# A change to a kernel

A Trainium2 kernel in Tile. Each change is traced through the code before it is run; then its result is given, and at the end why.

## The inputs

From the reference program:

~~~python
kernel_name = 'mk_sandwich_d1_jaxref_r4_b2c2d7'
_drawn_inputs = setup_inputs
def setup_inputs(seed: int=0):
    np.random.seed(seed)
    _w = jnp.asarray
    def _L0_attn_setup():
        import jax, jax.numpy as jnp
        import numpy as np
        import math
        B, T, D = (4, 1024, 512)
        H = 16
        HD = D // H
        L = 64
        K_TOP = 4
        key = jax.random.key(seed)
        ks = jax.random.split(key, 10)
        lim = 1.0 / math.sqrt(D)
        u = lambda k, shape: jax.random.uniform(k, shape, jnp.float32, -lim, lim)
        return {'hidden_states': jax.random.normal(ks[0], (B, T, D), jnp.float32), 'Wq': u(ks[1], (D, D)), 'bq': u(ks[2], (D,)), 'Wk': u(ks[3], (D, D)), 'bk': u(ks[4], (D,)), 'Wv': u(ks[5], (D, D)), 'bv': u(ks[6], (D,)), 'Wo': u(ks[7], (D, D)), 'bo': u(ks[8], (D,)), 'latent_keys': jax.random.normal(ks[9], (L, D), jnp.float32) * 0.1}
    _L0_attn_in = _L0_attn_setup()
    def _L0_ffn_setup():
        import jax, jax.numpy as jnp
        import numpy as np
        D_MODEL = 512
        D_EXPERT = 2048
        EPS = 1e-08
        def ternary_quant(w):
            scale = jnp.mean(jnp.abs(w)) + EPS
            q = jnp.clip(jnp.round(w / scale), -1.0, 1.0) * scale
            return w + jax.lax.stop_gradient(q - w)
        key = jax.random.key(seed)
        k_x, k_up, k_gate, k_down = jax.random.split(key, 4)
        std_in = 1.0 / np.sqrt(D_MODEL)
        std_exp = 1.0 / np.sqrt(D_EXPERT)
        return {'x': jax.random.normal(k_x, (4, 512, D_MODEL), dtype=jnp.float32), 'W_up': jax.random.normal(k_up, (D_EXPERT, D_MODEL), dtype=jnp.float32) * std_in, 'W_gate': jax.random.normal(k_gate, (D_EXPERT, D_MODEL), dtype=jnp.float32) * std_in, 'W_down': jax.random.normal(k_down, (D_MODEL, D_EXPERT), dtype=jnp.float32) * std_exp}
    _L0_ffn_in = _L0_ffn_setup()
    _d = {'L0_attn_hidden_states': _L0_attn_in['hidden_states'], 'L0_attn_Wq': _L0_attn_in['Wq'], 'L0_attn_bq': _L0_attn_in['bq'], 'L0_attn_Wk': _L0_attn_in['Wk'], 'L0_attn_bk': _L0_attn_in['bk'], 'L0_attn_Wv': _L0_attn_in['Wv'], 'L0_attn_bv': _L0_attn_in['bv'], 'L0_attn_Wo': _L0_attn_in['Wo'], 'L0_attn_bo': _L0_attn_in['bo'], 'L0_attn_latent_keys': _L0_attn_in['latent_keys'], 'L0_ffn_W_up': _L0_ffn_in['W_up'], 'L0_ffn_W_gate': _L0_ffn_in['W_gate'], 'L0_ffn_W_down': _L0_ffn_in['W_down']}
    _x0 = _d['L0_attn_hidden_states']
    _d['L0_attn_hidden_states'] = jax.random.normal(jax.random.fold_in(jax.random.key(seed), 1), (2, 2048, 512), dtype=_x0.dtype)
    del _x0
    return _d
def setup_inputs(seed=0):
    import zlib
    import numpy as np
    out = dict(_drawn_inputs(seed))
    spreads = {}
    factors = {'L0_attn_bq': 3.303}
    for name, (base, spread) in spreads.items():
        noise = np.random.default_rng([zlib.crc32(name.encode()), seed]).standard_normal(out[name].shape)
        drawn = base * np.exp(spread * noise) if base else spread * noise
        out[name] = jnp.asarray(drawn.astype(out[name].dtype))
    for name, factor in factors.items():
        out[name] = (out[name] * factor).astype(out[name].dtype)
    return out
~~~

## The kernel

This version passes the check below. Lines that stand in the diff are not repeated here, as marked.

~~~python
import math
from contextlib import ExitStack
import concourse.bass as bass
import concourse.tile as tile
from concourse import mybir
from concourse.masks import make_identity
from concourse._compat import with_exitstack
F32 = mybir.dt.float32
F32R = mybir.dt.float32r
AF = mybir.ActivationFunctionType
ALU = mybir.AluOpType
AX = mybir.AxisListType
P = 128
H = 16
HD = 32
L = 64
K_TOP = 4
LN_EPS = 1e-5
QUANT_EPS = 1e-8
MAGIC = 1.5 * 2.0**23
PAD = -3.0e38
TAKEN = -3.2e38
@with_exitstack
def latent_attention_ternary_glu(
    ctx: ExitStack,
    tc: tile.TileContext,
    x_in: bass.AP,
    wqT: bass.AP,
    wvT: bass.AP,
    woT: bass.AP,
    bqv: bass.AP,
    bo: bass.AP,
    latk: bass.AP,
    latv: bass.AP,
    wuT: bass.AP,
    wgT: bass.AP,
    wdT: bass.AP,
    out: bass.AP,
):
    nc = tc.nc
    NT, D = x_in.shape
    E = wuT.shape[1]
    DC = D // P
    EC = E // P
    TB = 512
    TT = TB // P
# ... lines 47 to 70 stand in the diff
    bqv_sb = wpool.tile([P, 2, DC], F32, name="bqv_sb")
    bo_sb = wpool.tile([P, D], F32, name="bo_sb")
    lk = wpool.tile([P, DC, 2 * L], F32, name="lk")
    lv = wpool.tile([P, H // 2, HP], F32, name="lv")
    nc.sync.dma_start(out=wq, in_=wqT.rearrange("(c p) n -> p c n", p=P))
    nc.sync.dma_start(out=lk, in_=latk)
    nc.sync.dma_start(out=bqv_sb, in_=bqv)
    nc.sync.dma_start(out=wv, in_=wvT.rearrange("(c p) n -> p c n", p=P))
# ... lines 79 to 104 stand in the diff
    nc.gpsimd.memset(ones, 1.0)
    minus_half = wpool.tile([P, TT], F32, name="minus_half")
    nc.gpsimd.memset(minus_half, -0.5)
    minus_magic = wpool.tile([P, 1], F32, name="minus_magic")
# ... lines 109 to 124 stand in the diff
        nc.vector.tensor_scalar(sc, total, 1.0 / (P * DC * CH), QUANT_EPS, ALU.mult, ALU.add)
# ... lines 126 to 196 stand in the diff
                    nc.tensor.matmul(
                        pls[pr][:, t * P : (t + 1) * P],
# ... lines 199 to 370 stand in the diff
    from concourse.bass_utils import run_bass_kernel_spmd
    a = {k.removeprefix("L0_attn_").removeprefix("L0_ffn_"): np.asarray(v) for k, v in inputs.items()}
    x = a["hidden_states"]
    B, T, D = x.shape
    lat = a["latent_keys"].reshape(L, H, HD)
    latk = np.zeros((P, D // P, 2 * L), lat.dtype)
    latv = np.zeros((P, H // 2, 2 * HD), lat.dtype)
    for h in range(H):
        c, j = divmod(h, P // HD)
        i = h % 2
        latk[j * HD : (j + 1) * HD, c, i * L : (i + 1) * L] = lat[:, h, :].T
        latv[i * L : (i + 1) * L, h // 2, i * HD : (i + 1) * HD] = lat[:, h, :]
    arrays = {
        "x": x.reshape(B * T, D),
        "wqT": a["Wq"].T,
        "wvT": a["Wv"].T,
        "woT": a["Wo"].T,
        "bqv": np.stack([a["bq"].reshape(-1, P).T, a["bv"].reshape(-1, P).T], axis=1),
        "bo": a["bo"].reshape(1, D),
        "latk": latk,
        "latv": latv,
        "wuT": a["W_up"].T,
        "wgT": a["W_gate"].T,
        "wdT": a["W_down"].T,
    }
    arrays = {f"in_{k}": np.ascontiguousarray(v) for k, v in arrays.items()}
    nc = bacc.Bacc("TRN2", target_bir_lowering=False, num_devices=1, dynamic_dma_scratch_size=1024)
    args = [
        nc.dram_tensor(k, v.shape, mybir.dt.from_np(v.dtype), kind="ExternalInput").ap()
        for k, v in arrays.items()
    ]
    args.append(nc.dram_tensor("out_x", (B * T, D), F32, kind="ExternalOutput").ap())
    with tile.TileContext(nc) as tc:
        latent_attention_ternary_glu(tc, *args)
    r = run_bass_kernel_spmd(nc, [arrays], core_ids=[0])
    return r.results[0]["out_x"].reshape(B, T, D)
~~~

## The check

Each version is built for the chip and then run in the instruction-level simulator with its race detector on. The run must end, and the outputs must be finite and agree with the reference within bounds. A version can fail by a data race, a semaphore race, a deadlock, NaN or inf, wrong values, a read of memory that it has not written, or a refusal by the build. The simulator fills memory that was never written with NaN and refuses most reads of bytes that still belong to an earlier tile. Tile gives a tile its slot at its first write; tiles of one tag take their slots in the order in which the code first writes them, while other ready work may be reordered; a deadlock over slots is found when the kernel is built. The race detector takes semaphore waits and drains, with what follows from them, as order. Queue order serves between TensorE's matmuls and transposes, except in the row-tile case below; on another engine it does not order a compute instruction's write after an earlier compute instruction's read, whatever the distance. It also counts as data races, when nothing orders them, two engines on one PSUM bank and 32-partition quadrant, reads included; two matmuls from different row tiles of one tiling mode into one bank and quadrant; and two Pool instructions in which different Q7 cores both read or both write the same 16 partitions, the cores being counted from each operand's start partition. A wait on an engine's compute instruction covers its earlier compute instructions. Most reads of SBUF or PSUM bytes last written under another tensor's name are refused, padding included.

## Change 1, to the kernel above

~~~diff
--- before.py
+++ after.py
@@ -47,24 +47,28 @@
     NB = NT // TB
     G = 2 * TT
     HP = P // 2
-    LW = L + K_TOP
     wpool = ctx.enter_context(tc.tile_pool(name="weights", bufs=1))
     work = ctx.enter_context(tc.tile_pool(name="work", bufs=2))
     small = ctx.enter_context(tc.tile_pool(name="small", bufs=4))
     ps_at = ctx.enter_context(tc.tile_pool(name="ps_at", bufs=2, space=bass.MemoryType.PSUM))
     ps_up = ctx.enter_context(tc.tile_pool(name="ps_up", bufs=1, space=bass.MemoryType.PSUM))
     ps_acc = ctx.enter_context(tc.tile_pool(name="ps_acc", bufs=TT, space=bass.MemoryType.PSUM))
+    ctx.enter_context(tc.manual_schedule())
     def at_psum(name):
         return ps_at.tile([P, 512], F32, tag="at", name=name)
+    def acc_psum(name):
+        return ps_acc.tile([P, D], F32, tag="acc", name=name)
+    def transposed(which, b, name, dtype):
+        return work.tile([P, DC, TB], dtype, tag=f"{which}{b % 2}", name=name, bufs=1)
+    x_tiles = {}
     def load_x(b):
-        tiles = []
+        x_tiles[b] = []
         for t in range(TT):
-            xt = work.tile([P, D], F32, tag="x", name=f"x_{b}_{t}", bufs=8)
+            xt = work.tile([P, D], F32, tag="x", name=f"x_{b}_{t}", bufs=3 * TT)
             r = b * TB + t * P
             nc.sync.dma_start(out=xt, in_=x_in[r : r + P, :])
-            tiles.append(xt)
-        return tiles
-    x_tiles = {0: load_x(0)}
+            x_tiles[b].append(xt)
+    load_x(0)
     wq = wpool.tile([P, DC, D], F32, name="wq")
     wv = wpool.tile([P, DC, D], F32, name="wv")
     wo = wpool.tile([P, DC, D], F32, name="wo")
@@ -79,26 +83,27 @@
     nc.sync.dma_start(out=lv, in_=latv)
     nc.sync.dma_start(out=bo_sb, in_=bo.to_broadcast([P, D]))
     CH = E
+    hT_0 = transposed("X", 0, "hT_0", F32)
+    attnT_0 = transposed("Y", 0, "attnT_0", F32)
     raw = {"u": [], "g": [], "d": []}
-    for c in range(DC):
-        w = wpool.tile([P, CH], F32, tag="chunk", name=f"raw_u_{c}", bufs=3 * DC)
-        nc.sync.dma_start(out=w, in_=wuT[c * P : (c + 1) * P, :])
-        raw["u"].append(w)
-    for c in range(DC):
-        w = wpool.tile([P, CH], F32, tag="chunk", name=f"raw_g_{c}", bufs=3 * DC)
-        nc.sync.dma_start(out=w, in_=wgT[c * P : (c + 1) * P, :])
-        raw["g"].append(w)
+    for n, src in (("u", wuT), ("g", wgT)):
+        for c in range(DC):
+            w = wpool.tile([P, CH], F32, tag="chunk", name=f"raw_{n}_{c}", bufs=3 * DC)
+            nc.sync.dma_start(out=w, in_=src[c * P : (c + 1) * P, :])
+            raw[n].append(w)
     nc.sync.dma_start(out=wo, in_=woT.rearrange("(c p) n -> p c n", p=P))
     for c in range(DC):
         if c < DC - 1:
             w = wpool.tile([P, CH], F32, tag="chunk", name=f"raw_d_{c}", bufs=3 * DC)
         else:
-            w = work.tile([P, CH], F32, tag="hT", name=f"raw_d_{c}", bufs=4)
+            w = work.tile([P, CH], F32, tag="Y1", name=f"raw_d_{c}", bufs=1)
         nc.sync.dma_start(
             out=w.rearrange("p (c n) -> p c n", n=D),
             in_=wdT[c * E // 4 : (c + 1) * E // 4, :].rearrange("(c p) n -> p c n", p=P),
         )
         raw["d"].append(w)
+    junk = work.tile([P, CH], F32, tag="X1", name="junk", bufs=1)
+    load_x(1)
     ident = wpool.tile([P, P], F32, name="ident")
     make_identity(nc, ident)
     ones = wpool.tile([P, P], F32, name="ones")
@@ -109,16 +114,13 @@
     nc.gpsimd.memset(minus_magic, -MAGIC)
     tern = {"u": [], "g": [], "d": []}
     scales = {}
-    def ternary(n):
-        chunks = raw[n]
-        part = small.tile([P, DC], F32, tag="wpart", name=f"part_{n}")
-        for c, w in enumerate(chunks):
-            nc.vector.tensor_reduce(
-                part[:, c : c + 1], w, AX.X, ALU.add, apply_absolute_value=True
-            )
-            yield
+    inverses = {}
+    sums = {n: wpool.tile([P, DC], F32, name=f"sums_{n}") for n in raw}
+    def sum_abs(n, c):
+        nc.scalar.activation(junk, raw[n][c], AF.Abs, accum_out=sums[n][:, c : c + 1])
+    def scale(n):
         tot = at_psum(f"tot_{n}")
-        nc.tensor.matmul(tot[:, :DC], lhsT=ones, rhs=part, start=True, stop=True)
+        nc.tensor.matmul(tot[:, :DC], lhsT=ones, rhs=sums[n], start=True, stop=True)
         total = small.tile([P, 1], F32, tag="wtotal", name=f"total_{n}")
         nc.vector.tensor_reduce(total, tot[:, :DC], AX.X, ALU.add)
         sc = wpool.tile([P, 1], F32, name=f"scale_{n}")
@@ -126,71 +128,82 @@
         scales[n] = sc
         inv = wpool.tile([P, 1], F32, name=f"inv_{n}")
         nc.vector.reciprocal(inv, sc)
-        for c, w in enumerate(chunks):
-            nc.vector.tensor_scalar(w, w, inv, MAGIC, ALU.mult, ALU.add)
-            q = wpool.tile([P, CH], F32R, tag="chunk", name=f"tern_{n}_{c}", bufs=3 * DC)
-            nc.scalar.activation(q, w, AF.Sign, bias=minus_magic)
-            tern[n].append(q)
-            yield
-    def ln_stats(srcs, name, scale=None):
-        n = len(srcs)
-        mv = small.tile([P, n, 2], F32, tag="mv", name=f"mv_{name}")
-        for i, s in enumerate(srcs):
-            st = small.tile([P, 6], F32, tag="st", name=f"st_{name}_{i}")
-            nc.vector.bn_stats(st, s)
-            nc.vector.bn_aggr(mv[:, i, :], st)
-        rs = small.tile([P, n], F32, tag="rs", name=f"rs_{name}")
-        square = 1.0 if scale is None else scale[1]
-        nc.gpsimd.tensor_scalar(rs, mv[:, :, 1], square, LN_EPS, ALU.mult, ALU.add)
-        nc.gpsimd.tensor_tensor(rs, rs, minus_half[:, :n], ALU.pow)
-        if scale is not None:
-            nc.gpsimd.tensor_scalar(rs, rs, scale[0], 0.0, ALU.mult, ALU.add)
-        return mv, rs
-    def ln_apply(dst, src, mv, rs, i):
-        nc.vector.tensor_scalar(
-            dst, src, mv[:, i, 0:1], rs[:, i : i + 1], ALU.subtract, ALU.mult
-        )
-    def ln_transposed(srcs, name, split):
-        mv, rs = ln_stats(srcs, name)
-        hT = work.tile([P, DC, TB], F32R if split else F32, tag="hT", name=f"hT_{name}", bufs=4)
-        lT = work.tile([P, DC, TB], F32R, tag="hT", name=f"lT_{name}", bufs=4) if split else None
-        for t in range(TT):
-            h = work.tile([P, D], F32, tag="row", name=f"h_{name}_{t}", bufs=3)
-            ln_apply(h, srcs[t], mv, rs, t)
-            pt = at_psum(f"pt_{name}_{t}")
-            for c in range(DC):
-                nc.tensor.transpose(pt[:, c * P : (c + 1) * P], h[:, c * P : (c + 1) * P], ident)
-            dst = hT[:, :, t * P : (t + 1) * P]
-            src = pt.rearrange("p (c k) -> p c k", k=P)
-            if split:
+        inverses[n] = inv
+    def rounded(n, c, engine):
+        w = raw[n][c]
+        engine.tensor_scalar(w, w, inverses[n], MAGIC, ALU.mult, ALU.add)
+    def sign(n, c):
+        q = wpool.tile([P, CH], F32R, tag="chunk", name=f"tern_{n}_{c}", bufs=3 * DC)
+        nc.scalar.activation(q, raw[n][c], AF.Sign, bias=minus_magic)
+        tern[n].append(q)
+    class Norm:
+        def __init__(self, name):
+            self.name = name
+            self.mv = small.tile([P, TT, 2], F32, tag="mv", name=f"mv_{name}")
+            self.rs = small.tile([P, TT], F32, tag="rs", name=f"rs_{name}")
+        def stats(self, t, src):
+            st = small.tile([P, 6], F32, tag="st", name=f"st_{self.name}_{t}")
+            nc.vector.bn_stats(st, src)
+            nc.vector.bn_aggr(self.mv[:, t, :], st)
+        def rstd(self, lo, hi, scale=None):
+            rs = self.rs[:, lo:hi]
+            square = 1.0 if scale is None else scale[1]
+            nc.gpsimd.tensor_scalar(rs, self.mv[:, lo:hi, 1], square, LN_EPS, ALU.mult, ALU.add)
+            nc.gpsimd.tensor_tensor(rs, rs, minus_half[:, : hi - lo], ALU.pow)
+            if scale is not None:
+                nc.gpsimd.tensor_scalar(rs, rs, scale[0], 0.0, ALU.mult, ALU.add)
+        def apply(self, dst, src, t):
+            nc.vector.tensor_scalar(
+                dst, src, self.mv[:, t, 0:1], self.rs[:, t : t + 1], ALU.subtract, ALU.mult
+            )
+    def row(name):
+        return work.tile([P, D], F32, tag="row", name=name, bufs=4)
+    def transpose_row(h, name):
+        pt = at_psum(f"pt_{name}")
+        for c in range(DC):
+            nc.tensor.transpose(pt[:, c * P : (c + 1) * P], h[:, c * P : (c + 1) * P], ident)
+        return pt.rearrange("p (c k) -> p c k", k=P)
+    class Attention:
+        def __init__(self, b, hT=None, attnT=None):
+            self.b = b
+            self.x = x_tiles[b]
+            self.hT = hT
+            self.attnT = attnT
+            self.norm_a = Norm(f"a{b}")
+            self.norm_o = Norm(f"o{b}")
+            self.norm_f = Norm(f"f{b}")
+            self.rows = {}
+            self.qT, self.w, self.top, self.m8, self.left, self.wT, self.pv = ({} for _ in range(7))
+            self.po = {}
+        def a_stats(self, t):
+            self.norm_a.stats(t, self.x[t])
+        def a_rstd(self, lo, hi):
+            self.norm_a.rstd(lo, hi)
+        def a_apply(self, t):
+            self.rows["a", t] = row(f"h_a{self.b}_{t}")
+            self.norm_a.apply(self.rows["a", t], self.x[t], t)
+        def a_trans(self, t, engine=None):
+            if self.hT is None:
+                self.hT = transposed("X", self.b, f"hT_{self.b}", F32)
+            src = transpose_row(self.rows.pop(("a", t)), f"a{self.b}_{t}")
+            dst = self.hT[:, :, t * P : (t + 1) * P]
+            if engine is nc.vector:
+                nc.vector.tensor_copy(dst, src)
+            else:
                 nc.scalar.copy(dst, src)
-                nc.vector.tensor_tensor(
-                    lT[:, :, t * P : (t + 1) * P], src, dst.bitcast(F32), ALU.subtract
-                )
-            elif t % 2 == 0:
-                nc.scalar.copy(dst, src)
-            else:
-                nc.vector.tensor_copy(dst, src)
-            if t % 2 == 1:
-                yield
-        return (hT, lT) if split else hT
-    h2T = {}
-    def attention(b):
-        x = x_tiles[b]
-        hT = yield from ln_transposed(x, f"a{b}", False)
-        attnT = work.tile([P, DC, TB], F32, tag="hT", name=f"attnT_{b}", bufs=4)
-        def logits(c):
-            nm = f"{b}_{c}"
+        def q(self, c):
+            nm = f"{self.b}_{c}"
             pq = at_psum(f"pq_{nm}")
             for k in range(DC):
                 nc.tensor.matmul(
-                    pq, lhsT=wq[:, k, c * P : (c + 1) * P], rhs=hT[:, k, :],
+                    pq, lhsT=wq[:, k, c * P : (c + 1) * P], rhs=self.hT[:, k, :],
                     start=(k == 0), stop=(k == DC - 1),
                 )
-            qT = work.tile([P, TB], F32, tag="qT", name=f"qT_{nm}", bufs=2)
-            nc.scalar.activation(qT, pq, AF.Identity, bias=bqv_sb[:, 0, c : c + 1])
-            ws = []
-            pls = [at_psum(f"pl_{nm}_{pr}") for pr in range(2)]
+            self.qT[c] = work.tile([P, TB], F32, tag="qT", name=f"qT_{nm}", bufs=2)
+            nc.scalar.activation(self.qT[c], pq, AF.Identity, bias=bqv_sb[:, 0, c : c + 1])
+        def l(self, c):
+            qT = self.qT.pop(c)
+            pls = [at_psum(f"pl_{self.b}_{c}_{pr}") for pr in range(2)]
             for t in range(TT):
                 for pr in range(2):
                     rows = slice(pr * HP, (pr + 1) * HP)
@@ -199,172 +212,381 @@
                         lhsT=qT[rows, t * P : (t + 1) * P], rhs=lk[rows, c, :],
                         start=True, stop=True, tile_position=(pr * HP, 0),
                     )
-            for hf, pl in enumerate(pls):
-                w = work.tile([P, G, LW], F32, tag="w", name=f"w_{nm}_{hf}", bufs=2)
-                left = work.tile([P, G, LW], F32, tag="left", name=f"left_{nm}_{hf}", bufs=1)
-                m8 = small.tile([P, G, 8], F32, tag="m8", name=f"m8_{nm}_{hf}")
-                ri = small.tile([P, G], F32, tag="ri", name=f"ri_{nm}_{hf}")
-                nc.gpsimd.memset(w[:, :, L:LW], PAD)
+            for pr in range(2):
+                i = 2 * c + pr
+                self.w[i] = work.tile([P, G, L], F32, tag="w", name=f"w_{self.b}_{i}", bufs=4)
                 nc.scalar.activation(
-                    w[:, :, 0:L], pl.rearrange("p (g l) -> p g l", l=L), AF.Copy,
+                    self.w[i], pls[pr].rearrange("p (g l) -> p g l", l=L), AF.Copy,
                     scale=1.0 / math.sqrt(HD),
                 )
-                for g in range(G):
-                    nc.vector.max(m8[:, g, :], w[:, g, 0:L])
-                nc.vector.memset(m8[:, :, K_TOP:8], PAD)
-                for g in range(G):
-                    nc.vector.match_replace(left[:, g, :], m8[:, g, :], w[:, g, :], TAKEN)
-                top = m8[:, :, 0:1]
-                nc.vector.tensor_tensor(
-                    w[:, :, 0:L], w[:, :, 0:L], top.to_broadcast([P, G, L]), ALU.subtract
-                )
-                nc.vector.tensor_tensor(
-                    w[:, :, L:LW], m8[:, :, 0:K_TOP], top.to_broadcast([P, G, K_TOP]),
-                    ALU.subtract,
-                )
-                nc.scalar.activation(w, w, AF.Exp)
-                nc.vector.tensor_reduce(ri, w[:, :, L:LW], AX.X, ALU.add)
-                nc.vector.reciprocal(ri, ri)
-                nc.vector.scalar_tensor_tensor(
-                    w[:, :, 0:L], left[:, :, 0:L], TAKEN, w[:, :, 0:L], ALU.is_equal, ALU.mult
-                )
-                pk = work.tile([P, G, L], F32, tag="pk", name=f"pk_{nm}_{hf}", bufs=4)
-                nc.vector.tensor_tensor(
-                    pk, w[:, :, 0:L],
-                    ri.rearrange("p (g o) -> p g o", o=1).to_broadcast([P, G, L]), ALU.mult,
-                )
-                ws.append(pk)
-            return ws
-        def values(c, ws):
-            nm = f"{b}_{c}"
-            wT = work.tile([P, 2, TB], F32, tag="wT", name=f"wT_{nm}", bufs=1)
+        def m(self, i):
+            m8 = small.tile([P, G, 8], F32, tag="m8", name=f"m8_{self.b}_{i}", bufs=2)
+            self.m8[i] = m8
+            for g in range(G):
+                nc.vector.max(m8[:, g, :], self.w[i][:, g, :])
+            nc.vector.memset(m8[:, :, K_TOP:8], PAD)
+        def r(self, i):
+            w, m8 = self.w[i], self.m8.pop(i)
+            left = work.tile([P, G, L], F32, tag="left", name=f"left_{self.b}_{i}", bufs=1)
+            self.left[i] = left
+            for g in range(G):
+                nc.vector.match_replace(left[:, g, :], m8[:, g, :], w[:, g, :], TAKEN)
+            best = m8[:, :, 0:1]
+            nc.vector.tensor_tensor(w, w, best.to_broadcast([P, G, L]), ALU.subtract)
+            self.top[i] = small.tile([P, G, K_TOP], F32, tag="top", name=f"top_{self.b}_{i}", bufs=2)
+            nc.vector.tensor_tensor(
+                self.top[i], m8[:, :, 0:K_TOP], best.to_broadcast([P, G, K_TOP]), ALU.subtract
+            )
+        def e(self, i):
+            nc.scalar.activation(self.top[i], self.top[i], AF.Exp)
+            nc.scalar.activation(self.w[i], self.w[i], AF.Exp)
+        def n(self, i):
+            w = self.w[i]
+            ri = small.tile([P, G], F32, tag="ri", name=f"ri_{self.b}_{i}")
+            nc.vector.tensor_reduce(ri, self.top.pop(i), AX.X, ALU.add)
+            nc.vector.reciprocal(ri, ri)
+            nc.vector.scalar_tensor_tensor(
+                w, self.left.pop(i), TAKEN, w, ALU.is_equal, ALU.mult
+            )
+            nc.vector.tensor_tensor(
+                w, w, ri.rearrange("p (g o) -> p g o", o=1).to_broadcast([P, G, L]), ALU.mult
+            )
+        def t(self, c):
+            nm = f"{self.b}_{c}"
+            self.wT[c] = work.tile([P, 2, TB], F32, tag="wT", name=f"wT_{nm}", bufs=1)
             for pr in range(2):
+                w = self.w.pop(2 * c + pr)
                 pw = at_psum(f"pw_{nm}_{pr}")
                 for t in range(TT):
                     nc.tensor.transpose(
-                        pw[:, t * P : (t + 1) * P], ws[pr][:, 2 * t : 2 * t + 2, :], ident
+                        pw[:, t * P : (t + 1) * P], w[:, 2 * t : 2 * t + 2, :], ident
                     )
-                if pr == 0:
-                    nc.scalar.copy(wT[:, pr, :], pw)
-                else:
-                    nc.vector.tensor_copy(wT[:, pr, :], pw)
-            pv = at_psum(f"pv_{nm}")
+                nc.scalar.copy(self.wT[c][:, pr, :], pw)
+        def v(self, c):
+            if self.attnT is None:
+                self.attnT = transposed("Y", self.b, f"attnT_{self.b}", F32)
+            self.pv[c] = at_psum(f"pv_{self.b}_{c}")
             for k in range(DC):
                 nc.tensor.matmul(
-                    pv, lhsT=wv[:, k, c * P : (c + 1) * P], rhs=hT[:, k, :],
+                    self.pv[c], lhsT=wv[:, k, c * P : (c + 1) * P], rhs=self.hT[:, k, :],
                     start=(k == 0), stop=False,
                 )
+        def y(self, c):
+            pv, wT = self.pv.pop(c), self.wT.pop(c)
             for pr in range(2):
                 nc.tensor.matmul(
                     pv[pr * HP : (pr + 1) * HP, :], lhsT=lv[:, 2 * c + pr, :], rhs=wT[:, pr, :],
                     start=False, stop=True, tile_position=(0, pr * HP),
                 )
-            nc.vector.tensor_scalar(
-                attnT[:, c, :], pv, bqv_sb[:, 1, c : c + 1], None, ALU.add
+            nc.scalar.activation(
+                self.attnT[:, c, :], pv, AF.Identity, bias=bqv_sb[:, 1, c : c + 1]
             )
-        ws = {0: logits(0)}
-        yield
-        for c in range(1, DC):
-            ws[c] = logits(c)
-            yield
-            values(c - 1, ws.pop(c - 1))
-            yield
-        yield
-        values(DC - 1, ws.pop(DC - 1))
-        yield
-        for hf in range(TT // 2):
-            os = []
-            for t in (2 * hf, 2 * hf + 1):
-                po = at_psum(f"po_{b}_{t}")
-                for c in range(DC):
+        def o(self, t, chunks=range(DC), psum=at_psum):
+            if t not in self.po:
+                self.po[t] = psum(f"po_{self.b}_{t}")
+            for c in chunks:
+                nc.tensor.matmul(
+                    self.po[t], lhsT=self.attnT[:, c, t * P : (t + 1) * P], rhs=wo[:, c, :],
+                    start=(c == 0), stop=(c == DC - 1),
+                )
+        def o_bias(self, t):
+            o = self.rows["o", t] = row(f"o_{self.b}_{t}")
+            nc.vector.tensor_tensor(o, self.po.pop(t), bo_sb, ALU.add)
+            self.norm_o.stats(t, o)
+        def o_rstd(self, lo, hi):
+            self.norm_o.rstd(lo, hi)
+        def o_apply(self, t, engine=nc.gpsimd):
+            o = self.rows.pop(("o", t))
+            self.norm_o.apply(o, o, t)
+            engine.tensor_tensor(self.x[t], self.x[t], o, ALU.add)
+        def f_stats(self, t):
+            self.norm_f.stats(t, self.x[t])
+        def f_rstd(self, lo, hi):
+            self.norm_f.rstd(lo, hi)
+        def f_apply(self, t):
+            self.rows["f", t] = row(f"h_f{self.b}_{t}")
+            self.norm_f.apply(self.rows["f", t], self.x[t], t)
+        def f_alloc(self):
+            self.hi = transposed("X", self.b, f"hT_f{self.b}", F32R)
+            self.lo = transposed("Y", self.b, f"lT_f{self.b}", F32R)
+        def f_trans(self, t):
+            src = transpose_row(self.rows.pop(("f", t)), f"f{self.b}_{t}")
+            dst = self.hi[:, :, t * P : (t + 1) * P]
+            nc.scalar.copy(dst, src)
+            nc.vector.tensor_tensor(
+                self.lo[:, :, t * P : (t + 1) * P], src, dst.bitcast(F32), ALU.subtract
+            )
+    class Experts:
+        def __init__(self, b, parts):
+            self.b = b
+            self.parts = parts
+            self.pu, self.pg, self.h, self.hid = {}, {}, {}, {}
+            self.norm = Norm(f"y{b}")
+        def up(self, n, e):
+            p = ps_up.tile([P, TB], F32, tag=n, name=f"p{n}_{self.b}_{e}")
+            for k in range(DC):
+                for i, part in enumerate(self.parts):
                     nc.tensor.matmul(
-                        po, lhsT=attnT[:, c, t * P : (t + 1) * P], rhs=wo[:, c, :],
-                        start=(c == 0), stop=(c == DC - 1),
+                        p, lhsT=tern[n][k][:, e * P : (e + 1) * P], rhs=part[:, k, :],
+                        start=(k == 0 and i == 0), stop=(k == DC - 1 and i == 1),
                     )
-                o = work.tile([P, D], F32, tag="row", name=f"o_{b}_{t}", bufs=3)
-                nc.vector.tensor_tensor(o, po, bo_sb, ALU.add)
-                os.append(o)
-            mv, rs = ln_stats(os, f"o{b}_{hf}")
-            for i, o in enumerate(os):
-                ln_apply(o, o, mv, rs, i)
-                xt = x[2 * hf + i]
-                nc.gpsimd.tensor_tensor(xt, xt, o, ALU.add)
-            yield
-        h2T[b] = yield from ln_transposed(x, f"f{b}", True)
-    def feed_forward(b, others):
-        parts = h2T.pop(b)
-        acc = [
-            ps_acc.tile([P, D], F32, tag="acc", name=f"acc_{b}_{t}") for t in range(TT)
-        ]
-        def down(e, hid):
+            (self.pu if n == "u" else self.pg)[e] = p
+        def tanh(self, e):
+            self.h[e] = work.tile([P, TB], F32, tag="hid", name=f"h_{self.b}_{e}", bufs=2)
+            nc.scalar.activation(self.h[e], self.pu[e], AF.Tanh, scale=half_u[0])
+        def silu(self, e):
+            nc.vector.scalar_tensor_tensor(
+                self.h[e], self.h[e], 1.0, self.pu.pop(e), ALU.add, ALU.mult
+            )
+        def gate(self, e):
+            nc.vector.tensor_tensor(self.h[e], self.h[e], self.pg.pop(e), ALU.mult)
+        def high(self, e):
+            hi = work.tile([P, TB], F32R, tag="hid_hi", name=f"hi_{self.b}_{e}", bufs=2)
+            nc.scalar.copy(hi, self.h[e])
+            self.hid[e] = [hi]
+        def low(self, e):
+            lo = work.tile([P, TB], F32R, tag="hid_lo", name=f"lo_{self.b}_{e}", bufs=2)
+            nc.vector.tensor_tensor(lo, self.h.pop(e), self.hid[e][0].bitcast(F32), ALU.subtract)
+            self.hid[e].append(lo)
+        def down(self, e):
+            if e == 0:
+                self.acc = [acc_psum(f"acc_{self.b}_{t}") for t in range(TT)]
             wd = tern["d"][e // DC][:, (e % DC) * D : (e % DC + 1) * D]
+            hid = self.hid.pop(e)
             for t in range(TT):
                 for i, part in enumerate(hid):
                     nc.tensor.matmul(
-                        acc[t], lhsT=part[:, t * P : (t + 1) * P], rhs=wd,
+                        self.acc[t], lhsT=part[:, t * P : (t + 1) * P], rhs=wd,
                         start=(e == 0 and i == 0), stop=(e == EC - 1 and i == 1),
                     )
-        before = None
-        for e in range(EC):
-            pu = ps_up.tile([P, TB], F32, tag="up", name=f"pu_{b}_{e}")
-            pg = ps_up.tile([P, TB], F32, tag="gate", name=f"pg_{b}_{e}")
-            for n, p in (("u", pu), ("g", pg)):
-                for k in range(DC):
-                    for i, part in enumerate(parts):
-                        nc.tensor.matmul(
-                            p, lhsT=tern[n][k][:, e * P : (e + 1) * P], rhs=part[:, k, :],
-                            start=(k == 0 and i == 0), stop=(k == DC - 1 and i == 1),
-                        )
-            h = work.tile([P, TB], F32, tag="hid", name=f"h_{b}_{e}", bufs=2)
-            hi = work.tile([P, TB], F32R, tag="hid_hi", name=f"hi_{b}_{e}", bufs=2)
-            lo = work.tile([P, TB], F32R, tag="hid_lo", name=f"lo_{b}_{e}", bufs=2)
-            nc.scalar.activation(h, pu, AF.Tanh, scale=half_u[0])
-            nc.vector.scalar_tensor_tensor(h, h, 1.0, pu, ALU.add, ALU.mult)
-            nc.vector.tensor_tensor(h, h, pg, ALU.mult)
-            nc.scalar.copy(hi, h)
-            nc.vector.tensor_tensor(lo, h, hi.bitcast(F32), ALU.subtract)
-            if before is not None:
-                down(*before)
-            before = (e, (hi, lo))
-            next(others, None)
-        down(*before)
-        x = x_tiles.pop(b)
-        mv, rs = ln_stats(acc, f"y{b}", out_scale)
-        for t in range(TT):
-            y = work.tile([P, D], F32, tag="row", name=f"y_{b}_{t}", bufs=3)
-            ln_apply(y, acc[t], mv, rs, t)
-            nc.gpsimd.tensor_tensor(x[t], x[t], y, ALU.add)
-            r = b * TB + t * P
-            nc.sync.dma_start(out=out[r : r + P, :], in_=x[t])
+        def y_stats(self, t):
+            self.norm.stats(t, self.acc[t])
+        def y_rstd(self, lo, hi):
+            self.norm.rstd(lo, hi, out_scale)
+        def y_out(self, t, engine=nc.gpsimd):
+            x = x_tiles[self.b][t]
+            y = row(f"y_{self.b}_{t}")
+            self.norm.apply(y, self.acc[t], t)
+            engine.tensor_tensor(x, x, y, ALU.add)
+            r = self.b * TB + t * P
+            nc.sync.dma_start(out=out[r : r + P, :], in_=x)
     half_u = []
     out_scale = []
-    def prepare():
-        yield from ternary("u")
-        half = wpool.tile([P, 1], F32, name="half_u")
-        nc.vector.tensor_scalar_mul(half, scales["u"], 0.5)
-        half_u.append(half)
-        yield from ternary("g")
-        yield from ternary("d")
-        first = wpool.tile([P, 1], F32, name="out_scale")
-        square = wpool.tile([P, 1], F32, name="out_square")
-        nc.vector.tensor_scalar(first, half, scales["g"], scales["d"], ALU.mult, ALU.mult)
-        nc.vector.tensor_tensor(square, first, first, ALU.mult)
-        out_scale.extend((first, square))
-    prep = prepare()
-    for _ in attention(0):
-        for _ in range(2):
-            next(prep, None)
-    for _ in prep:
-        pass
+    A = Attention(0, hT_0, attnT_0)
+    for t in range(TT):
+        A.a_stats(t)
+        if t % 2:
+            A.a_rstd(t - 1, t + 1)
+    for t in range(TT):
+        A.a_apply(t)
+        A.a_trans(t, nc.vector if t % 2 else nc.scalar)
+    A.q(0)
+    sum_abs("u", 0)
+    A.l(0)
+    sum_abs("u", 1)
+    A.q(1)
+    A.m(0)
+    A.r(0)
+    A.e(0)
+    sum_abs("u", 2)
+    sum_abs("u", 3)
+    for i in range(8):
+        c = i // 2
+        if i < 7:
+            A.m(i + 1)
+        A.n(i)
+        if i < 7:
+            A.r(i + 1)
+            A.e(i + 1)
+        if i % 2 == 0:
+            if c < DC - 1:
+                A.l(c + 1)
+        else:
+            A.t(c)
+            if c + 2 < DC:
+                A.q(c + 2)
+            A.v(c)
+            A.y(c)
+            for t in range(TT):
+                A.o(t, [c], acc_psum)
+        if i == 0:
+            scale("u")
+            half = wpool.tile([P, 1], F32, name="half_u")
+            nc.vector.tensor_scalar_mul(half, scales["u"], 0.5)
+            half_u.append(half)
+            for k in range(DC):
+                rounded("u", k, nc.gpsimd)
+        elif i == 1:
+            sum_abs("g", 0)
+            sum_abs("g", 1)
+        elif i == 2:
+            sign("u", 0)
+            sum_abs("g", 2)
+        elif i == 3:
+            sum_abs("g", 3)
+            sign("u", 1)
+            scale("g")
+            for k in range(DC):
+                rounded("g", k, nc.gpsimd)
+        elif i == 4:
+            sign("u", 2)
+            sign("u", 3)
+        elif i == 5:
+            sign("g", 0)
+            sign("g", 1)
+        elif i == 6:
+            sign("g", 2)
+            sum_abs("d", 0)
+        else:
+            sign("g", 3)
+            sum_abs("d", 1)
+            sum_abs("d", 2)
+            sum_abs("d", 3)
+    nxt = Attention(1)
+    A.o_bias(0)
+    A.o_bias(1)
+    A.o_rstd(0, 2)
+    A.o_bias(2)
+    A.o_bias(3)
+    A.o_rstd(2, 4)
+    for t in range(TT):
+        nxt.a_stats(t)
+    nxt.a_rstd(0, 4)
+    for t in range(TT):
+        A.o_apply(t, nc.vector if t % 2 else nc.gpsimd)
+    for t in range(TT):
+        A.f_stats(t)
+        if t % 2:
+            A.f_rstd(t - 1, t + 1)
+    A.f_alloc()
+    for t in range(TT):
+        A.f_apply(t)
+    for t in range(TT):
+        A.f_trans(t)
+    scale("d")
+    first = wpool.tile([P, 1], F32, name="out_scale")
+    square = wpool.tile([P, 1], F32, name="out_square")
+    nc.vector.tensor_scalar(first, half, scales["g"], scales["d"], ALU.mult, ALU.mult)
+    nc.vector.tensor_tensor(square, first, first, ALU.mult)
+    out_scale.extend((first, square))
+    for k in range(DC):
+        rounded("d", k, nc.gpsimd)
+    def pieces(A, after):
+        at = {(e, k): [] for e in range(EC) for k in range(4)}
+        def put(e, k, f, *args):
+            at[e, k].append(lambda: f(*args))
+        put(0, 0, A.a_apply, 0)
+        put(0, 0, A.a_apply, 1)
+        put(0, 1, A.a_trans, 0)
+        put(0, 1, A.a_trans, 1)
+        put(0, 1, A.a_apply, 2)
+        put(0, 1, A.a_apply, 3)
+        put(0, 2, A.a_trans, 2)
+        put(0, 2, A.a_trans, 3)
+        put(1, 0, A.q, 0)
+        put(1, 1, A.l, 0)
+        put(2, 0, A.q, 1)
+        put(2, 2, A.l, 1)
+        put(3, 0, A.q, 2)
+        put(4, 0, A.q, 3)
+        put(5, 1, A.l, 2)
+        put(7, 1, A.l, 3)
+        for i in range(8):
+            put(2 + i, 0, A.m, i)
+            put(2 + i, 2, A.r, i)
+            put(3 + i, 3, A.e, i)
+            put(3 + i, 1, A.n, i)
+        for c in range(DC):
+            put(4 + 2 * c, 2, A.t, c)
+            put(5 + 2 * c, 0, A.v, c)
+            put(5 + 2 * c, 0, A.y, c)
+        put(11, 1, A.o, 0)
+        put(11, 2, A.o, 1)
+        put(11, 2, A.o_bias, 0)
+        put(12, 0, A.o, 2)
+        put(12, 0, A.o_bias, 1)
+        put(12, 0, A.o_rstd, 0, 2)
+        put(12, 1, A.o, 3)
+        put(12, 1, A.o_bias, 2)
+        put(12, 2, A.o_apply, 0)
+        put(12, 2, A.o_apply, 1)
+        put(12, 2, A.o_bias, 3)
+        put(12, 2, A.o_rstd, 2, 4)
+        put(13, 0, A.o_apply, 2)
+        put(13, 0, A.o_apply, 3)
+        put(13, 1, A.f_stats, 0)
+        put(13, 1, A.f_stats, 1)
+        put(13, 1, A.f_rstd, 0, 2)
+        put(13, 2, A.f_stats, 2)
+        put(13, 2, A.f_stats, 3)
+        put(13, 2, A.f_rstd, 2, 4)
+        put(14, 0, A.f_apply, 0)
+        put(14, 0, A.f_apply, 1)
+        put(14, 1, A.f_alloc)
+        put(14, 1, A.f_trans, 0)
+        put(14, 1, A.f_trans, 1)
+        put(14, 1, A.f_apply, 2)
+        put(14, 1, A.f_apply, 3)
+        put(15, 0, A.f_trans, 2)
+        put(15, 0, A.f_trans, 3)
+        if after is not None:
+            put(14, 2, after.a_stats, 0)
+            put(14, 2, after.a_stats, 1)
+            put(15, 1, after.a_stats, 2)
+            put(15, 1, after.a_stats, 3)
+            put(15, 1, after.a_rstd, 0, 4)
+        return at
+    prev = None
     for b in range(NB):
-        if b + 1 < NB:
-            x_tiles[b + 1] = load_x(b + 1)
-            others = attention(b + 1)
-        else:
-            others = iter(())
-        feed_forward(b, others)
-        for _ in others:
-            pass
+        if b > 0:
+            A, nxt = nxt, after
+        after = None
+        F = Experts(b, (A.hi, A.lo))
+        at = {}
+        for e in range(EC):
+            if e == 4 and b + 2 < NB:
+                load_x(b + 2)
+            if e == 4:
+                after = Attention(b + 2) if b + 2 < NB else None
+                if b + 1 < NB:
+                    later = pieces(nxt, after)
+                    at.update({k: v for k, v in later.items() if k[0] >= 4})
+            elif e == 0 and b + 1 < NB:
+                at.update({k: v for k, v in pieces(nxt, None).items() if k[0] < 4})
+            def do(k):
+                for f in at.get((e, k), ()):
+                    f()
+            F.up("u", e)
+            do(3)
+            F.tanh(e)
+            do(0)
+            F.silu(e)
+            F.up("g", e)
+            do(1)
+            F.gate(e)
+            F.high(e)
+            if e > 0:
+                F.down(e - 1)
+            elif prev is not None:
+                prev.down(EC - 1)
+            if b == 0 and e < 4:
+                sign("d", e)
+            do(2)
+            if e == 0 and prev is not None:
+                for t in range(TT):
+                    prev.y_stats(t)
+                prev.y_rstd(0, TT)
+            if e == 1 and prev is not None:
+                for t in range(TT):
+                    prev.y_out(t)
+            F.low(e)
+        prev = F
+    prev.down(EC - 1)
+    for t in range(TT):
+        prev.y_stats(t)
+        prev.y_rstd(t, t + 1)
+    for t in range(TT):
+        prev.y_out(t, nc.vector if t % 2 else nc.gpsimd)
 def kernel(**inputs):
     import numpy as np
     import concourse.bacc as bacc
~~~

### Trace

1. Hunks in order.
- Setup: `LW` goes, `ctx.enter_context(tc.manual_schedule())` enters, `x` grows from 8 to 12 slots, and `hT` (4 slots) becomes tags X0, X1, Y0, Y1 with one slot each.
- Weights: the loads become one loop, `raw_d_3` moves to Y1, `junk` takes X1, and `load_x(1)` comes early.
- Ternary: |w| sums move to ScalarE with `accum_out`, and rounding moves to Pool.
- Norm/Attention: the generators become methods; `w` has 64 columns and 4 slots without PAD columns; `top` is new; `pk` goes.
- Experts: methods, with `ps_up` tags "u" and "g".
- Driver: explicit placement by `(e, k)`, with `y_stats`/`y_out` of block b run inside block b+1.

2. Space, in bytes per partition.
- Weights: wq, wv, wo 24576; chunk 12×8192 = 98304; lk, lv, bo 6144; bqv 32; ident and ones 1024; minus_half and minus_magic 64; scale, inv, sums 9×32 = 288; half, out_scale, out_square 96. Sum 130528.
- Work: x 24576, X/Y 32768, row 8192, qT 4096, w 8192, left 2048, wT 4096, hid group 12288. Sum 96256.
- Small: wtotal, mv, rs, st, ri 5×128 = 640, m8 512, top 256. Sum 1408.
- Total 228192. The Trainium skill's SBUF page gives 224 KiB active, 229376. Less the 1024 set by `dynamic_dma_scratch_size=1024` that is 228352, just above the total.

PSUM: 2 + 2 + 4 = 8 banks, full and legal.

3. Does the chunk ring close? Eleven raw tiles leave one of 12 slots for tern_u_0. Tern_u_1 needs raw_u_0, freed by `sign("u", 0)` at i = 2; tern_u_1 is written at i = 3. Tern_d_0 needs raw_g_3, freed at i = 7. Tern_d_3 needs raw_d_2, freed by `sign("d", 2)`. `raw_d_3` in Y1 is last read by `sign("d", 3)` at b = 0, e = 3; attnT_1 is first written at (5,0). `down(4)` reads d[1] at e = 5, and sign("d",1) ran at e = 1. Each producer precedes its reader.

4. X/Y tags. X0: hT_0 is last read in `v(3)`, then hi_0 is written by `f_trans`. X1: junk's last write is sum_abs("d",3) at i = 7, then hT_1 at b = 0, e = 0. Block b's nxt takes X of the other parity, whose earlier hi was last read by `up` at e = 15 of block b−1. attnT of nxt is last read by o(3) at (12,1), and lT follows at 14. No reader is left behind.

5. Attention order inside a block; `do(3)` runs before 0, 1, 2. For i = 0: m (2,0), r (2,2), e (3,3), n (3,1), then r(1) at (3,2), so `left` with one slot is free. For i = 7: m (9,0), r (9,2), e (10,3), n (10,1), t(3) (10,2), y(3) (11,0), o(0) (11,1). `w`: l(2) at (5,1) needs w0 and w1, released by t(0) at (4,2), after n(1) at (4,1). l(3) at (7,1) follows t(1) at (6,2). `qT`: q2 and q3 are both held until l(2) and l(3), two slots. `wT`: t(c), then y(c), one slot. "at" banks: o(0), o(1), o_bias(0), o(2), o_bias(1), o(3), o_bias(2): never more than two live.

6. Does `match_replace` misbehave without PAD columns? `m8[:, :, K_TOP:8]` holds −3.0e38, which `w` no longer contains. A value with no match leaves nothing to replace; the four maxima become TAKEN and `is_equal` keeps exactly those. The Trainium skill does not say what an unmatched value does, so some risk stays. `top` − best gives the four exponents for the sum, as the removed columns did.

7. Row and column tiles. `l` writes pr 0 and pr 1 to two different banks; each is read by ScalarE before reuse. `y` uses column tiles with start=False after `v`, whose first matmul covers 128 partitions. The Trainium skill's PSUM page says first_mm clears the bits of the whole bank over the written quadrants; all quadrants are covered and then set, so `y` adds. In setup, `A.o(t, [c], acc_psum)` keeps four open groups in four banks, so no clear reaches another group.

8. Are sums initialised? `accum_out=sums[n][:, c : c + 1]` writes each of four columns before `scale(n)`: u before i = 0, g by i = 3, d by i = 7. `junk` is only written. Pool's `rounded` touches SBUF alone, with every operand starting at partition 0, so each Q7 core keeps its own partitions.

9. acc slots across blocks. At b = 1, e = 0, `prev.down(15)` ends acc_0 and `y_stats` reads it. At e = 1, `F.down(0)` first-writes acc_1 in the same four banks, while `prev.y_out(t)`, which reads acc_0, stands later in the code. Can these wait on each other? TensorE waits at down(0) for VectorE's `apply`. VectorE has before it silu(1), gate(1) and nothing needing down(0): `up("g", 1)` precedes down(0), y_rstd on Pool was issued at e = 0, and l(0)'s matmuls at (1,1) precede too. y rows need the h_a rows, freed by transposes at e = 0. The wait graph has no cycle; TensorE merely stalls. Only a scheduler bound to one global order would stop here, and the check says other ready work may be reordered. `manual_schedule` itself is not printed, so this is the open point.

10. Remaining rings. `x`: load_x(3) at b = 1, e = 4 needs x_0, released by y_out at e = 1. mv/rs order is a1, f0, o1, f1, a2, y0, o2: four slots, each read out before its reuse. Rows: at most four live (o_bias 0..3, f_apply 0..3). hid_hi: hi of e and e−1, two slots. The last block has `at = {}` and after None; the tail runs prev.down(15), stats and y_out.

11. Forecast: the arithmetic is preserved and every ring closes. The riskiest new access is acc_1's first write ahead of acc_0's last read, closed by VectorE's `apply` depending on nothing behind `F.down(0)`. A deadlock at build is the leading alternative, then the unmatched PAD. A pass is expected.

Verdict before the run: it passes the check (chance of passing: 70 in 100).

### Result

The version passed the check.

## Why change 1 passed

A near version deadlocked:

~~~text
DeadlockException: Deadlock detected!
Tile hT_1_823 (needed by I-829, InstTensorCopy from kernel.py::193) is waiting for a slot of tag 'X1' of pool 'work' (bufs=1); all of that tag's slots are held by raw_d_3_121.
Tile pt_a1_2_845 (needed by I-846, InstMatmult from kernel.py::164) is waiting for a slot of tag 'at' of pool 'ps_at' (bufs=2); all of that tag's slots are held by pt_a1_0_824, pt_a1_1_830.
If the tiles on a line above must be live at the same time, raise bufs= for their tag or give some of them another tag.
  line 625, in kernel: with tile.TileContext(nc) as tc:
~~~

From that version to this one:

~~~diff
--- before.py
+++ after.py
@@ -97,5 +97,5 @@
             w = wpool.tile([P, CH], F32, tag="chunk", name=f"raw_d_{c}", bufs=3 * DC)
         else:
-            w = work.tile([P, CH], F32, tag="X1", name=f"raw_d_{c}", bufs=1)
+            w = work.tile([P, CH], F32, tag="Y1", name=f"raw_d_{c}", bufs=1)
         nc.sync.dma_start(
             out=w.rearrange("p (c n) -> p c n", n=D),
@@ -103,5 +103,5 @@
         )
         raw["d"].append(w)
-    junk = work.tile([P, CH], F32, tag="Y1", name="junk", bufs=1)
+    junk = work.tile([P, CH], F32, tag="X1", name="junk", bufs=1)
     load_x(1)
     ident = wpool.tile([P, P], F32, name="ident")
~~~

The tight place is the one-slot tags X1 and Y1. `raw_d_3` stays live until `sign("d", e)` at b = 0, e = 3, while `hT_1` is first written by `put(0, 1, A.a_trans, 0)` at e = 0. In the near version `raw_d_3` had `tag="X1"`: the copy into `hT_1` waited for a slot whose last reader, `sign("d", 3)`, stands later in the code and on the same ScalarE as `nc.scalar.copy(dst, src)`. The message names the copy into `hT_1` and the holder `raw_d_3`; that `sign("d", 3)` is its last reader is read from the code. Its second line follows: `pt_a1_0` and `pt_a1_1` hold both "at" slots because their copies cannot run, so `pt_a1_2` gets none and TensorE stops too. That ScalarE keeps code order here is likely, from `manual_schedule()`.

With `tag="Y1"`, the next tile is `attnT_1`, first written by `y(0)` at (5, 0), after e = 3. X1 now holds `junk`, last written by `sum_abs("d", 3)` at i = 7, before e = 0. Both hunks are needed: a `junk` left in Y1 would have had to wait for `raw_d_3` (not run).

The rule is from the check and the message: a tile takes its slot at its first write, so the old holder's last access must not have to wait for that write, through data or through the order of one engine. The deadlock was found at build, so nothing reached a chip.

The trace in hindsight. The forecast was right. Step 3 decided it, with "attnT_1 is first written at (5,0)" after `sign("d", 3)` at e = 3; step 4 did the same for `junk` and `hT_1`. The recounts hold: 130528 + 96256 + 1408 = 228192. Step 9 left the unprinted `manual_schedule` open; the pass shows that `F.down(0)` may stand before `prev.y_out(t)`, since TensorE can wait while VectorE goes on. Step 6's doubt over an unmatched PAD is settled for the simulator only.

To carry over. When long-lived weights borrow a one-slot tag from a later tile under a hand-set order, compare the place of the weight's last read with the place of the later tile's first write, above all when both run on one engine.
